# A change to a kernel

A Trainium2 kernel in raw Bass. Each change is traced through the code before it is run; then its result is given, and at the end why.

## The inputs

From the reference program:

~~~python
kernel_name = 'mk_dlrm_tower_d1_rec_r8_5a60a1'
~~~

The reference program's inputs, by name, type and shape:

~~~text
r_dense_proj: float32 [512, 128]
ids: int32 [512, 26]
tbl_0: float32 [1250, 128]
tbl_1: float32 [12500, 128]
tbl_2: float32 [1000, 128]
tbl_3: float32 [1000, 128]
tbl_4: float32 [1250, 128]
tbl_5: float32 [1250, 128]
tbl_6: float32 [1000, 128]
tbl_7: float32 [1000, 128]
tbl_8: float32 [1000, 128]
tbl_9: float32 [12500, 128]
tbl_10: float32 [125000, 128]
tbl_11: float32 [12500, 128]
tbl_12: float32 [1250, 128]
tbl_13: float32 [12500, 128]
tbl_14: float32 [12500, 128]
tbl_15: float32 [12500, 128]
tbl_16: float32 [1250, 128]
tbl_17: float32 [12500, 128]
tbl_18: float32 [12500, 128]
tbl_19: float32 [1000, 128]
tbl_20: float32 [1250, 128]
tbl_21: float32 [1000, 128]
tbl_22: float32 [1250, 128]
tbl_23: float32 [1000, 128]
tbl_24: float32 [1250, 128]
tbl_25: float32 [1000, 128]
W_top1: float32 [607, 512]
b_top1: float32 [512]
W_top2: float32 [512, 256]
b_top2: float32 [256]
W_top3: float32 [256, 1]
~~~

## The kernel

This version passes the check below.

~~~python
from contextlib import ExitStack
import concourse.bass as bass
from concourse import mybir
F32 = mybir.dt.float32
F32R = mybir.dt.float32r
I32 = mybir.dt.int32
ALU = mybir.AluOpType
ACT = mybir.ActivationFunctionType
P = 128
TILES = 4
D = 128
FEATURES = 26
VECS = FEATURES + 1
NPAIRS = VECS * (VECS - 1) // 2
S = 4
QUAD = P // S
GROUPS = P // S
UNIT = 8
UNITS = GROUPS // UNIT
GBANKS = 2
HID1, HID2 = 512, 256
HP = 125
ROUNDS = [[2], [3], [6, 7], [8, 19], [21, 23], [0, 4], [5, 12], [25]]
NK = [8, 8, 8, 8, 8, 10, 10, 8]
NR = len(ROUNDS)
WIDE = 2
ONEHOT = [f for fs in ROUNDS for f in fs]
FIRST_OF = [sum(len(fs) for fs in ROUNDS[:r]) for r in range(NR)]
NH = len(ONEHOT)
MAXK = max(NK)
GATHERED = [f for f in range(FEATURES) if f not in ONEHOT]
BATCHES = [GATHERED[0:4], GATHERED[4:7], GATHERED[7:10], GATHERED[10:13]]
NB = len(BATCHES)
MAXB = max(len(b) for b in BATCHES)
PIECE = 2
PIECES = [(r, i) for r in range(NR) for i in range(NK[r] // PIECE)]
TSLOTS = 3
PSLOTS = 3
HOTS = PIECE * PSLOTS
GSLOTS = 6
AFTER_HOT = {(0, 1, 0): 7, (0, 1, 2): 11, (0, 2, 1): 15}
AFTER_GRAM = {(3, 1, 0): 1, (3, 1, 1): 2, (3, 1, 2): 3, (3, 2, 0): 4, (3, 2, 1): 5, (3, 2, 2): 6, (3, 3, 0): 7,
              (3, 3, 1): 8}
FBANKS = 4
WARM_UPS = 18
SLOT_OF = [0] + [f + 1 for f in GATHERED] + [f + 1 for f in ONEHOT]
FIRST_GATHERED = 1
FIRST_HOT = 1 + len(GATHERED)
HALF = VECS // 2
PAIR_COLS = HALF + 1
THIRDS = 3
THIRD = VECS // THIRDS
KROWS = THIRD * PAIR_COLS
def order_of_work():
    def gram(t, *units):
        return [("gram", t, u) for u in units]
    def batch(t, i):
        return [("batch", t, i)]
    def hot(r):
        return [("hot", r)]
    out = hot(0) + hot(1) + hot(2) + [("dense",)] + batch(0, 0) + hot(3) + batch(0, 1) + batch(0, 2)
    out += hot(4) + batch(0, 3) + hot(5) + batch(1, 0) + batch(1, 1) + hot(6) + batch(1, 2) + batch(1, 3)
    out += hot(7) + batch(2, 0) + gram(0, 0, 1, 2, 3) + batch(2, 1)
    out += gram(1, 0) + batch(2, 2) + [("turn", 0)] + gram(1, 1) + [("l1", 0)] + gram(1, 2) + [("h1t", 0)]
    out += batch(2, 3) + gram(1, 3) + [("l2", 0)] + gram(2, 0) + [("turn", 1)] + batch(3, 0) + gram(2, 1)
    out += [("l1", 1)] + gram(2, 2) + [("h1t", 1)] + batch(3, 1) + gram(2, 3) + [("l2", 1)] + batch(3, 2)
    out += [("turn", 2)] + batch(3, 3) + gram(3, 0) + [("l1", 2)] + gram(3, 1) + [("h1t", 2)] + gram(3, 2)
    out += [("l2", 2)] + gram(3, 3) + [("turn", 3), ("l1", 3), ("h1t", 3), ("l2", 3)]
    return out
STEPS = order_of_work()
FILLS = []
for step in STEPS:
    if step[0] == "hot":
        FILLS += [("fill", FIRST_OF[step[1]] + k) for k in range(len(ROUNDS[step[1]]))]
    elif step[0] in ("dense", "batch"):
        FILLS.append(step)
FILL_OF = {s: i for i, s in enumerate(FILLS)}
assert sorted(FILLS) == sorted([("dense",)] + [("fill", o) for o in range(NH)]
                               + [("batch", t, i) for t in range(TILES) for i in range(NB)])
LAST_FILL = [max(i for i, s in enumerate(FILLS) if s[0] != "batch" or s[1] == t) for t in range(TILES)]
BY_DVE = [s[0] == "batch" and i > FILL_OF["fill", NH - 1] for i, s in enumerate(FILLS)]
L2_BANK = FBANKS - 1
BANK_OF = [i % FBANKS if i <= FILL_OF["fill", NH - 1] else (i - FILL_OF["fill", NH - 1]) % (FBANKS - 1)
           for i in range(len(FILLS))]
FORMER = [max([j for j in range(i) if BANK_OF[j] == BANK_OF[i]], default=None) for i in range(len(FILLS))]
LAST_IN_L2 = max(i for i in range(len(FILLS)) if BANK_OF[i] == L2_BANK)
LANDS = [16 * sum(len(BATCHES[m % NB]) for m in range(n % GSLOTS, n + 1, GSLOTS)) for n in range(TILES * NB)]
def piece(r, i):
    return PIECES.index((r, i))
BC_LANDS = [16 * (r // TSLOTS + 1) for r in range(NR)]
TABLE_LANDS = [32 * sum(len(ROUNDS[m]) for m in range(r % TSLOTS, r + 1, TSLOTS)) for r in range(NR)]
def build(nc, ins, out):
    tables = [ins[f"tbl_{f}"] for f in range(FEATURES)]
    W1, W2 = ins["W_top1"], ins["W_top2"]
    assert all(tables[f].shape[0] == HP * NK[r] for r in range(NR) for f in ROUNDS[r])
    with ExitStack() as ctx:
        def sb(name, shape, dt):
            return ctx.enter_context(nc.sbuf_tensor(name, shape, dt))
        def sem(name):
            return ctx.enter_context(nc.semaphore(name))
        vec = sb("vec", [P, TILES, P, QUAD], F32)
        gathered = sb("gathered", [P, GSLOTS, MAXB, D], F32)
        dense = sb("dense", [P, TILES, D], F32)
        dense_t = sb("dense_t", [P, TILES, P], F32)
        ids_sb = sb("ids_sb", [P, TILES, FEATURES], I32)
        ident = sb("ident", [P, P], F32)
        row_id8_i = sb("row_id8_i", [P, 8], I32)
        row_id8 = sb("row_id8", [P, 8], F32)
        row_id10_i = sb("row_id10_i", [P, 10], I32)
        row_id10 = sb("row_id10", [P, 10], F32)
        tab_raw = sb("tab_raw", [P, TSLOTS, WIDE, MAXK * D], F32)
        ids_bc = sb("ids_bc", [P, TSLOTS, WIDE, TILES * P], I32)
        tab_hi = sb("tab_hi", [P, PSLOTS, WIDE, PIECE * D], F32R)
        tab_lo = sb("tab_lo", [P, PSLOTS, WIDE, PIECE * D], F32R)
        hot = sb("hot", [P, HOTS, WIDE, TILES * P], F32R)
        w1_raw = sb("w1_raw", [P, THIRDS, HID1], F32)
        w1_hi = sb("w1_hi", [P, THIRDS, HID1], F32R)
        w1_lo = sb("w1_lo", [P, THIRDS, HID1], F32R)
        w1_dense = sb("w1_dense", [P, HID1], F32)
        w1_second = sb("w1_second", [P, HID1], F32)
        w2_sb = sb("w2_sb", [P, 4, HID2], F32)
        b2_sb = sb("b2_sb", [1, HID2], F32)
        ones = sb("ones", [1, P], F32)
        ones_r = sb("ones_r", [1, P], F32R)
        b2_hi = sb("b2_hi", [1, HID2], F32R)
        b2_lo = sb("b2_lo", [1, HID2], F32R)
        w3_bc = sb("w3_bc", [P, HID2], F32)
        second = sb("second", [P, PAIR_COLS], I32)
        pairs = sb("pairs", [P, 2, PAIR_COLS, GROUPS], F32)
        by_sample = sb("by_sample", [P, 2, QUAD, PAIR_COLS], F32)
        turned_hi = sb("turned_hi", [P, 2, THIRDS, P], F32R)
        turned_lo = sb("turned_lo", [P, 2, THIRDS, P], F32R)
        h1 = sb("h1", [P, HID1], F32)
        h1t = sb("h1t", [P, 4, P], F32)
        y = sb("y", [P, TILES], F32)
        fill_ps = ctx.enter_context(nc.psum_tensor("fill_ps", [P, FBANKS, 512], F32))
        gram_ps = ctx.enter_context(nc.psum_tensor("gram_ps", [P, GBANKS, 512], F32))
        l1_ps = ctx.enter_context(nc.psum_tensor("l1_ps", [P, HID1], F32))
        turn_ps = ctx.enter_context(nc.psum_tensor("turn_ps", [P, 4, P], F32))
        l2_out = fill_ps[:, L2_BANK, 0:HID2]
        ids_landed = sem("ids_landed")
        dense_landed = sem("dense_landed")
        w1_landed = [sem(f"w1_landed{k}") for k in range(THIRDS)]
        dense_w1_landed = sem("dense_w1_landed")
        w2_landed = sem("w2_landed")
        w3_landed = sem("w3_landed")
        b2_landed = sem("b2_landed")
        second_landed = sem("second_landed")
        first_half_landed = sem("first_half_landed")
        table_landed = [sem(f"table_landed{i}") for i in range(TSLOTS)]
        bc_landed = [sem(f"bc_landed{i}") for i in range(TSLOTS)]
        batch_landed = [sem(f"batch_landed{i}") for i in range(GSLOTS)]
        ident_zeroed = sem("ident_zeroed")
        ident_made = sem("ident_made")
        row_ids_made = sem("row_ids_made")
        row_ids_cast = sem("row_ids_cast")
        pads_zeroed = sem("pads_zeroed")
        pairs_zeroed = sem("pairs_zeroed")
        bias_rows_set = sem("bias_rows_set")
        ones_set = sem("ones_set")
        tab_hi_made = sem("tab_hi_made")
        tab_lo_made = sem("tab_lo_made")
        hot_made = sem("hot_made")
        piece_used = sem("piece_used")
        fill_made = sem("fill_made")
        dense_turned = sem("dense_turned")
        fill_copied_act = sem("fill_copied_act")
        fill_copied_dve = sem("fill_copied_dve")
        gram_made = sem("gram_made")
        first_taken = sem("first_taken")
        second_taken = sem("second_taken")
        by_sample_made = sem("by_sample_made")
        turned = sem("turned")
        turned_hi_made = sem("turned_hi_made")
        turned_lo_made = sem("turned_lo_made")
        w1_summed = sem("w1_summed")
        w1_hi_made = sem("w1_hi_made")
        w1_lo_made = sem("w1_lo_made")
        b2_split = sem("b2_split")
        l1_made = sem("l1_made")
        h1_made = sem("h1_made")
        h1t_made = sem("h1t_made")
        h1t_copied = sem("h1t_copied")
        l2_made = sem("l2_made")
        y_made = sem("y_made")
        out_written = sem("out_written")
        def fill_copy(copy, step, bank):
            src = fill_ps[:, bank, :]
            if step[0] == "fill":
                return copy(vec[:, :, :, FIRST_HOT + step[1]].rearrange("p t (g s) -> p t g s", s=S),
                            src.rearrange("p (s g t) -> p t g s", t=TILES, s=S))
            if step[0] == "dense":
                return copy(vec[:, :, :, 0].rearrange("p t (g s) -> p t g s", s=S),
                            src.rearrange("p (t s g) -> p t g s", t=TILES, s=S))
            n = len(BATCHES[step[2]])
            first = FIRST_GATHERED + sum(len(b) for b in BATCHES[:step[2]])
            return copy(vec[:, step[1], :, first:first + n].rearrange("p (g s) n -> p g s n", s=S),
                        src[:, 0:n * P].rearrange("p (n s g) -> p g s n", n=n, s=S))
        def wait_copied(eng, i):
            n = sum(BY_DVE[:i + 1])
            eng.wait_ge(fill_copied_act, i + 1 - n)
            if n:
                eng.wait_ge(fill_copied_dve, n)
        def wait_piece_used(eng, c):
            r, i = PIECES[c]
            if i == NK[r] // PIECE - 1:
                eng.wait_ge(fill_made, FILL_OF["fill", FIRST_OF[r] + len(ROUNDS[r]) - 1] + 1)
            else:
                eng.wait_ge(piece_used, c + 1 - r)
        def gram_block(i, columns):
            return gram_ps[:, i % GBANKS, 0:UNIT * VECS].rearrange("p (g a) -> p a g", g=UNIT)[:, columns, :]
        def pair_block(t, u, columns):
            return pairs[:, t % 2, columns, UNIT * u:UNIT * (u + 1)]
        block = ctx.enter_context(nc.Block())
        @block.sync
        def _(sp):
            def load_tables(r):
                slot = r % TSLOTS
                if r >= TSLOTS:
                    sp.wait_ge(hot_made, PIECE * (piece(r - TSLOTS, 0) + NK[r - TSLOTS] // PIECE))
                n = len(ROUNDS[r])
                own_ids = ins["ids_hot"][FIRST_OF[r]:FIRST_OF[r] + n, :].rearrange("(o n) q -> o (n q)", o=1)
                sp.dma_start(ids_bc[:, slot, 0:n, :].rearrange("p n q -> p (n q)"),
                             own_ids.to_broadcast([P, n * TILES * P])).then_inc(bc_landed[slot], 16)
                if r >= TSLOTS:
                    sp.wait_ge(tab_lo_made, piece(r - TSLOTS, 0) + NK[r - TSLOTS] // PIECE)
                for k, f in enumerate(ROUNDS[r]):
                    src = tables[f].rearrange("(p k) d -> p (k d)", p=HP)
                    first = NK[0] // 2 * D if r == 0 else 0
                    for a, b in ((0, 112), (112, HP)):
                        sp.dma_start(tab_raw[a:b, slot, k, first:NK[r] * D], src[a:b, first:]) \
                            .then_inc(table_landed[slot], 16)
            sp.dma_start(ids_sb[:], ins["ids"].rearrange("(q t) f -> q t f", t=TILES)).then_inc(ids_landed, 16)
            for r in range(NR):
                load_tables(r)
                if r == TSLOTS - 1:
                    sp.dma_start(dense[:], ins["r_dense_proj"].rearrange("(q t) d -> q t d", t=TILES)) \
                        .then_inc(dense_landed, 16)
                if r == NR - 2:
                    for k in range(THIRDS):
                        sp.dma_start(w1_raw[:, k, :], ins["w1_pairs"][k]).then_inc(w1_landed[k], 16)
            sp.dma_start(w1_dense[:], W1[0:D, :]).then_inc(dense_w1_landed, 16)
            sp.dma_start(w1_second[:], W1[D + NPAIRS:D + NPAIRS + D, :]).then_inc(dense_w1_landed, 16)
            sp.dma_start(second[:], ins["second"]).then_inc(second_landed, 16)
            sp.dma_start(w2_sb[:], W2.rearrange("(k p) n -> p k n", p=P)).then_inc(w2_landed, 16)
            sp.dma_start(b2_sb[:], ins["b_top2"].rearrange("(a n) -> a n", a=1)).then_inc(b2_landed, 16)
            sp.dma_start(w3_bc[:], ins["W_top3"].rearrange("n o -> o n").to_broadcast([P, HID2])) \
                .then_inc(w3_landed, 16)
            sp.wait_ge(y_made, TILES)
            sp.dma_start(out.rearrange("(q t) o -> q (t o)", t=TILES), y[:]).then_inc(out_written, 16)
            sp.wait_ge(out_written, 16)
        @block.gpsimd
        def _(pool):
            nc.gpsimd.iota(row_id8_i[:], pattern=[[1, 8]], base=0, channel_multiplier=8).then_inc(row_ids_made, 1)
            nc.gpsimd.iota(row_id10_i[:], pattern=[[1, 10]], base=0, channel_multiplier=10) \
                .then_inc(row_ids_made, 1)
            nc.gpsimd.memset(ident[:], 0.0).then_inc(ident_zeroed, 1)
            pool.wait_ge(ident_zeroed, 1)
            nc.gpsimd.affine_select(out=ident[:], in_=ident[:], compare_op=ALU.not_equal, fill=1.0, base=0,
                                    pattern=[[-1, P]], channel_multiplier=1).then_inc(ident_made, 1)
            pool.wait_ge(ids_landed, 16)
            for t in range(TILES):
                for i in range(NB):
                    n = t * NB + i
                    if n >= GSLOTS:
                        pool.wait_ge(fill_made, FILL_OF["batch", (n - GSLOTS) // NB, (n - GSLOTS) % NB] + 1)
                    for j, f in enumerate(BATCHES[i]):
                        if (t, i, j) in AFTER_HOT:
                            pool.wait_ge(hot_made, AFTER_HOT[t, i, j])
                        if (t, i, j) in AFTER_GRAM:
                            pool.wait_ge(gram_made, AFTER_GRAM[t, i, j])
                        pool.indirect_dma_start(
                            out=gathered[:, n % GSLOTS, j, :], out_offset=None, in_=tables[f],
                            in_offset=bass.IndirectOffsetOnAxis(ap=ids_sb[:, t, f:f + 1], axis=0),
                        ).then_inc(batch_landed[n % GSLOTS], 16)
        @block.scalar
        def _(act):
            half = NK[0] // 2 * D
            for a, b in ((0, 112), (112, HP)):
                act.dma_start(tab_raw[a:b, 0, 0, 0:half],
                              tables[ONEHOT[0]].rearrange("(p k) d -> p (k d)", p=HP)[a:b, 0:half]) \
                    .then_inc(first_half_landed, 16)
            def split_piece(c):
                r, i = PIECES[c]
                if r == 0 and i == 0:
                    act.wait_ge(first_half_landed, 32)
                elif i == (NK[r] // PIECE // 2 if r == 0 else 0):
                    act.wait_ge(table_landed[r % TSLOTS], TABLE_LANDS[r])
                if c >= PSLOTS:
                    wait_piece_used(act, c - PSLOTS)
                n = len(ROUNDS[r])
                nc.scalar.copy(tab_hi[0:HP, c % PSLOTS, 0:n, :],
                               tab_raw[0:HP, r % TSLOTS, 0:n, PIECE * D * i:PIECE * D * (i + 1)]) \
                    .then_inc(tab_hi_made, 1)
            def copy_fill(i):
                act.wait_ge(fill_made, i + 1)
                if FILLS[i] == ("dense",):
                    nc.scalar.copy(dense_t[:], fill_ps[:, BANK_OF[i], :].rearrange("p (t q) -> p t q", t=TILES)) \
                        .then_inc(dense_turned, 1)
                fill_copy(nc.scalar.copy, FILLS[i], BANK_OF[i]).then_inc(fill_copied_act, 1)
            for c in range(PSLOTS):
                split_piece(c)
            for step in STEPS:
                kind = step[0]
                if kind == "hot":
                    r = step[1]
                    for i in range(NK[r] // PIECE - 1):
                        if piece(r, i) + PSLOTS < len(PIECES):
                            split_piece(piece(r, i) + PSLOTS)
                    for k in range(len(ROUNDS[r])):
                        copy_fill(FILL_OF["fill", FIRST_OF[r] + k])
                    if piece(r, NK[r] // PIECE - 1) + PSLOTS < len(PIECES):
                        split_piece(piece(r, NK[r] // PIECE - 1) + PSLOTS)
                    if r >= NR - THIRDS:
                        k = r - (NR - THIRDS)
                        act.wait_ge(w1_landed[k], 16)
                        nc.scalar.copy(w1_hi[:, k, :], w1_raw[:, k, :]).then_inc(w1_hi_made, 1)
                elif step in FILL_OF and not BY_DVE[FILL_OF[step]]:
                    copy_fill(FILL_OF[step])
                elif kind == "gram":
                    _, t, u = step
                    i = UNITS * t + u
                    act.wait_ge(gram_made, i + 1)
                    if i == 0:
                        act.wait_ge(pairs_zeroed, 1)
                    if t >= 2 and u == 0:
                        act.wait_ge(by_sample_made, t - 1)
                    nc.scalar.copy(pair_block(t, u, slice(0, PAIR_COLS)), gram_block(i, slice(HALF, VECS))) \
                        .then_inc(first_taken, 1)
                elif kind == "turn":
                    t = step[1]
                    act.wait_ge(turned, t + 1)
                    if t == 0:
                        act.wait_ge(bias_rows_set, 2)
                    if t >= 2:
                        act.wait_ge(l1_made, t - 1)
                    nc.scalar.copy(turned_hi[0:KROWS, t % 2, :, :], turn_ps[0:KROWS, 0:THIRDS, :]) \
                        .then_inc(turned_hi_made, 1)
                elif kind == "l1":
                    t = step[1]
                    act.wait_ge(l1_made, t + 1)
                    if t >= 1:
                        act.wait_ge(h1t_made, t)
                    nc.scalar.activation(h1[:], l1_ps[:], ACT.Relu).then_inc(h1_made, 1)
                elif kind == "h1t":
                    t = step[1]
                    act.wait_ge(h1t_made, t + 1)
                    if t >= 1:
                        act.wait_ge(l2_made, t)
                    nc.scalar.copy(h1t[:], turn_ps[:]).then_inc(h1t_copied, 1)
        @block.vector
        def _(dve):
            dve.wait_ge(row_ids_made, 2)
            nc.vector.tensor_copy(row_id8[:], row_id8_i[:]).then_inc(row_ids_cast, 1)
            nc.vector.tensor_copy(row_id10[:], row_id10_i[:]).then_inc(row_ids_cast, 1)
            nc.vector.memset(vec[:, :, :, VECS:QUAD], 0.0).then_inc(pads_zeroed, 1)
            dve.wait_ge(row_ids_cast, 2)
            for c, (r, i) in enumerate(PIECES):
                row_id, n, slot = row_id8 if NK[r] == 8 else row_id10, len(ROUNDS[r]), r % TSLOTS
                if i == 0:
                    dve.wait_ge(bc_landed[slot], BC_LANDS[r])
                if c >= PSLOTS:
                    wait_piece_used(dve, c - PSLOTS)
                for k in range(PIECE):
                    j = PIECE * i + k
                    nc.vector.tensor_scalar(hot[0:HP, (PIECE * c + k) % HOTS, 0:n, :], ids_bc[0:HP, slot, 0:n, :],
                                            row_id[0:HP, j:j + 1], None, ALU.is_equal).then_inc(hot_made, 1)
                dve.wait_ge(tab_hi_made, c + 1)
                nc.vector.tensor_tensor(tab_lo[0:HP, c % PSLOTS, 0:n, :],
                                        tab_raw[0:HP, slot, 0:n, PIECE * D * i:PIECE * D * (i + 1)],
                                        tab_hi[0:HP, c % PSLOTS, 0:n, :].bitcast(F32), ALU.subtract) \
                    .then_inc(tab_lo_made, 1)
            nc.vector.memset(pairs[:], 0.0).then_inc(pairs_zeroed, 1)
            nc.vector.memset(turned_hi[96:P, :, :, :].bitcast(F32), 1.0).then_inc(bias_rows_set, 1)
            nc.vector.memset(turned_lo[96:P, :, :, :].bitcast(F32), 0.0).then_inc(bias_rows_set, 1)
            nc.vector.memset(ones[:], 1.0).then_inc(ones_set, 1)
            dve.wait_ge(dense_w1_landed, 32)
            nc.vector.tensor_tensor(w1_dense[:], w1_dense[:], w1_second[:], ALU.add).then_inc(w1_summed, 1)
            dve.wait_ge(ones_set, 1)
            dve.wait_ge(b2_landed, 16)
            nc.vector.tensor_copy(ones_r[:], ones[:]).then_inc(b2_split, 1)
            nc.vector.tensor_copy(b2_hi[:], b2_sb[:]).then_inc(b2_split, 1)
            dve.wait_ge(b2_split, 2)
            nc.vector.tensor_tensor(b2_lo[:], b2_sb[:], b2_hi[:].bitcast(F32), ALU.subtract).then_inc(b2_split, 1)
            for k in range(THIRDS):
                dve.wait_ge(w1_hi_made, k + 1)
                nc.vector.tensor_tensor(w1_lo[:, k, :], w1_raw[:, k, :], w1_hi[:, k, :].bitcast(F32),
                                        ALU.subtract).then_inc(w1_lo_made, 1)
            dve.wait_ge(second_landed, 16)
            for step in STEPS:
                kind = step[0]
                if step in FILL_OF and BY_DVE[FILL_OF[step]]:
                    i = FILL_OF[step]
                    dve.wait_ge(fill_made, i + 1)
                    fill_copy(nc.vector.tensor_copy, step, BANK_OF[i]).then_inc(fill_copied_dve, 1)
                elif kind == "gram":
                    _, t, u = step
                    i = UNITS * t + u
                    dve.wait_ge(first_taken, i + 1)
                    nc.vector.copy_predicated(pair_block(t, u, slice(0, HALF)),
                                              second[:, 0:HALF].unsqueeze(2).to_broadcast([P, HALF, UNIT]),
                                              gram_block(i, slice(0, HALF))).then_inc(second_taken, 1)
                    if u == UNITS - 1:
                        dve.wait_ge(second_taken, i + 1)
                        if t >= 2:
                            dve.wait_ge(turned, t - 1)
                        nc.vector.transpose(by_sample[:, t % 2, :, :].rearrange("p n a -> p a n"),
                                            pairs[:, t % 2, :, :]) \
                            .then_inc(by_sample_made, 1)
                elif kind == "turn":
                    t = step[1]
                    dve.wait_ge(turned_hi_made, t + 1)
                    if t == 0:
                        dve.wait_ge(bias_rows_set, 2)
                    if t >= 2:
                        dve.wait_ge(l1_made, t - 1)
                    nc.vector.tensor_tensor(turned_lo[0:KROWS, t % 2, :, :], turn_ps[0:KROWS, 0:THIRDS, :],
                                            turned_hi[0:KROWS, t % 2, :, :].bitcast(F32), ALU.subtract) \
                        .then_inc(turned_lo_made, 1)
                elif kind == "l2":
                    t = step[1]
                    dve.wait_ge(l2_made, t + 1)
                    if t == 0:
                        dve.wait_ge(w3_landed, 16)
                    nc.vector.scalar_tensor_tensor(out=l2_out, in0=l2_out, scalar=0.0,
                                                   in1=w3_bc[:], op0=ALU.max, op1=ALU.mult,
                                                   accum_out=y[:, t:t + 1]).then_inc(y_made, 1)
        @block.tensor
        def _(pe):
            pe.wait_ge(ident_made, 1)
            for _ in range(WARM_UPS):
                nc.tensor.transpose(turn_ps[:, 0, :], ident[:], ident[:])
            for step in STEPS:
                kind = step[0]
                if kind == "hot":
                    r = step[1]
                    n, fills = len(ROUNDS[r]), [FILL_OF["fill", FIRST_OF[r] + k] for k in range(len(ROUNDS[r]))]
                    for i in range(NK[r] // PIECE):
                        c, last_piece = piece(r, i), i == NK[r] // PIECE - 1
                        for f in range(n):
                            if i == 0 and FORMER[fills[f]] is not None:
                                wait_copied(pe, FORMER[fills[f]])
                            into = fill_ps[:, BANK_OF[fills[f]], :]
                            for k in range(PIECE):
                                if f == 0:
                                    pe.wait_ge(hot_made, PIECE * c + k + 1)
                                    pe.wait_ge(tab_lo_made, c + 1)
                                first, last = i == 0 and k == 0, last_piece and k == PIECE - 1
                                one_hot = hot[0:HP, (PIECE * c + k) % HOTS, f, :]
                                nc.tensor.matmul(into, tab_hi[0:HP, c % PSLOTS, f, k * D:(k + 1) * D], one_hot,
                                                 start=first, stop=False)
                                used = nc.tensor.matmul(into, tab_lo[0:HP, c % PSLOTS, f, k * D:(k + 1) * D],
                                                        one_hot, start=False, stop=last)
                            if last_piece:
                                used.then_inc(fill_made, 1)
                            elif f == n - 1:
                                used.then_inc(piece_used, 1)
                elif kind in ("dense", "batch"):
                    i = FILL_OF[step]
                    into = fill_ps[:, BANK_OF[i], :]
                    if FORMER[i] is not None:
                        wait_copied(pe, FORMER[i])
                    if kind == "dense":
                        pe.wait_ge(dense_landed, 16)
                        vectors = [dense[:, t, :] for t in range(TILES)]
                    else:
                        n = step[1] * NB + step[2]
                        pe.wait_ge(batch_landed[n % GSLOTS], LANDS[n])
                        vectors = [gathered[:, n % GSLOTS, j, :] for j in range(len(BATCHES[step[2]]))]
                    for j, v in enumerate(vectors):
                        last = nc.tensor.transpose(into[:, j * P:(j + 1) * P], v, ident[:])
                    last.then_inc(fill_made, 1)
                elif kind == "gram":
                    _, t, u = step
                    i = UNITS * t + u
                    if i == 0:
                        pe.wait_ge(pads_zeroed, 1)
                    if u == 0:
                        wait_copied(pe, LAST_FILL[t])
                    if i >= GBANKS:
                        pe.wait_ge(second_taken, i - GBANKS + 1)
                    for g in range(UNIT):
                        for s in range(S):
                            own = vec[:, t, S * (UNIT * u + g) + s, :]
                            last = nc.tensor.matmul(
                                gram_ps[QUAD * s:QUAD * (s + 1), i % GBANKS, g * VECS:(g + 1) * VECS],
                                own, own[:, 0:VECS], start=True, stop=True)
                    last.then_inc(gram_made, 1)
                elif kind == "turn":
                    t = step[1]
                    pe.wait_ge(by_sample_made, t + 1)
                    if t >= 1:
                        pe.wait_ge(h1t_copied, t)
                    for k in range(THIRDS):
                        last = nc.tensor.transpose(turn_ps[0:KROWS, k, :],
                                                   by_sample[:, t % 2, THIRD * k:THIRD * (k + 1), :]
                                                   .rearrange("p n a -> p (n a)"), ident[:])
                    last.then_inc(turned, 1)
                elif kind == "l1":
                    t = step[1]
                    if t == 0:
                        pe.wait_ge(w1_summed, 1)
                        pe.wait_ge(dense_turned, 1)
                        pe.wait_ge(w1_hi_made, THIRDS)
                        pe.wait_ge(w1_lo_made, THIRDS)
                    else:
                        pe.wait_ge(h1_made, t)
                    nc.tensor.matmul(l1_ps[:], dense_t[:, t, :], w1_dense[:], start=True, stop=False)
                    pe.wait_ge(turned_hi_made, t + 1)
                    for k in range(THIRDS):
                        nc.tensor.matmul(l1_ps[:], turned_hi[:, t % 2, k, :], w1_hi[:, k, :], start=False, stop=False)
                        nc.tensor.matmul(l1_ps[:], turned_hi[:, t % 2, k, :], w1_lo[:, k, :], start=False, stop=False)
                    pe.wait_ge(turned_lo_made, t + 1)
                    for k in range(THIRDS):
                        last = nc.tensor.matmul(l1_ps[:], turned_lo[:, t % 2, k, :], w1_hi[:, k, :], start=False,
                                                stop=(k == THIRDS - 1))
                    last.then_inc(l1_made, 1)
                elif kind == "h1t":
                    t = step[1]
                    pe.wait_ge(h1_made, t + 1)
                    pe.wait_ge(turned_lo_made, t + 1)
                    for k in range(4):
                        last = nc.tensor.transpose(turn_ps[:, k, :], h1[:, k * P:(k + 1) * P], ident[:])
                    last.then_inc(h1t_made, 1)
                elif kind == "l2":
                    t = step[1]
                    if t == 0:
                        pe.wait_ge(b2_split, 3)
                        pe.wait_ge(w2_landed, 16)
                        wait_copied(pe, LAST_IN_L2)
                    else:
                        pe.wait_ge(y_made, t)
                    nc.tensor.matmul(l2_out, ones_r[:], b2_hi[:], start=True, stop=False)
                    nc.tensor.matmul(l2_out, ones_r[:], b2_lo[:], start=False, stop=False)
                    pe.wait_ge(h1t_copied, t + 1)
                    for k in range(4):
                        last = nc.tensor.matmul(l2_out, h1t[:, k, :], w2_sb[:, k, :],
                                                start=False, stop=(k == 3))
                    last.then_inc(l2_made, 1)
def takes_second(n, k):
    return k < HALF and k < n <= k + HALF
def second_columns(np):
    own = np.zeros((QUAD, PAIR_COLS), np.int32)
    for n in range(VECS):
        for k in range(PAIR_COLS):
            own[n, k] = takes_second(n, k)
    return np.tile(own, (S, 1))
def pair_rows(np, w1, b1):
    laid = np.zeros((THIRDS, P, w1.shape[1]), w1.dtype)
    row_of = {}
    for m in range(VECS):
        for n in range(m + 1, VECS):
            row_of[m, n] = D + len(row_of)
    for n in range(VECS):
        for k in range(PAIR_COLS):
            m = k if takes_second(n, k) else k + HALF
            if 1 <= (n - m) % VECS <= HALF:
                a, b = sorted((SLOT_OF[m], SLOT_OF[n]))
                laid[n // THIRD, PAIR_COLS * (n % THIRD) + k] = w1[row_of.pop((a, b))]
    assert not row_of
    laid[0, KROWS] = b1
    return laid
def kernel(**inputs):
    import numpy as np
    import concourse.bacc as bacc
    from concourse.bass_utils import run_bass_kernel_spmd as run
    nc = bacc.Bacc("TRN2", target_bir_lowering=False, num_devices=1)
    arrays, aps = {}, {}
    laid_out = {name: np.ascontiguousarray(a) for name, a in inputs.items()}
    laid_out["ids_hot"] = np.ascontiguousarray(laid_out["ids"][:, ONEHOT].T)
    laid_out["w1_pairs"] = pair_rows(np, laid_out["W_top1"], laid_out["b_top1"])
    laid_out["second"] = second_columns(np)
    for name, a in laid_out.items():
        arrays[f"in_{name}"] = a
        aps[name] = nc.dram_tensor(f"in_{name}", a.shape, mybir.dt.from_np(a.dtype), kind="ExternalInput").ap()
    out = nc.dram_tensor("out_y", (TILES * P, 1), F32, kind="ExternalOutput").ap()
    build(nc, aps, out)
    r = run(nc, [arrays], core_ids=[0])
    return r.results[0]["out_y"]
~~~

## The check

Each version is built for the chip and then run in the instruction-level simulator with its race detector on. The run must end, and the outputs must be finite and agree with the reference within bounds. A version can fail by a data race, a semaphore race, a deadlock, NaN or inf, wrong values, a read of memory that it has not written, or a refusal by the build. The simulator fills memory that was never written with NaN and refuses most reads of bytes that still belong to an earlier tile.

## Change 1, to the kernel above

~~~diff
--- before.py
+++ after.py
@@ -20,8 +20,8 @@
 GBANKS = 2
 HID1, HID2 = 512, 256
 HP = 125
-ROUNDS = [[2], [3], [6, 7], [8, 19], [21, 23], [0, 4], [5, 12], [25]]
-NK = [8, 8, 8, 8, 8, 10, 10, 8]
+ROUNDS = [[2], [3], [6], [7, 8], [19, 21], [23, 25], [0, 4], [5, 12]]
+NK = [8, 8, 8, 8, 8, 8, 10, 10]
 NR = len(ROUNDS)
 WIDE = 2
 ONEHOT = [f for fs in ROUNDS for f in fs]
@@ -42,7 +42,7 @@
 AFTER_GRAM = {(3, 1, 0): 1, (3, 1, 1): 2, (3, 1, 2): 3, (3, 2, 0): 4, (3, 2, 1): 5, (3, 2, 2): 6, (3, 3, 0): 7,
               (3, 3, 1): 8}
 FBANKS = 4
-WARM_UPS = 18
+WARM_UPS = 16
 SLOT_OF = [0] + [f + 1 for f in GATHERED] + [f + 1 for f in ONEHOT]
 FIRST_GATHERED = 1
 FIRST_HOT = 1 + len(GATHERED)
@@ -63,9 +63,9 @@
     out += hot(7) + batch(2, 0) + gram(0, 0, 1, 2, 3) + batch(2, 1)
     out += gram(1, 0) + batch(2, 2) + [("turn", 0)] + gram(1, 1) + [("l1", 0)] + gram(1, 2) + [("h1t", 0)]
     out += batch(2, 3) + gram(1, 3) + [("l2", 0)] + gram(2, 0) + [("turn", 1)] + batch(3, 0) + gram(2, 1)
-    out += [("l1", 1)] + gram(2, 2) + [("h1t", 1)] + batch(3, 1) + gram(2, 3) + [("l2", 1)] + batch(3, 2)
-    out += [("turn", 2)] + batch(3, 3) + gram(3, 0) + [("l1", 2)] + gram(3, 1) + [("h1t", 2)] + gram(3, 2)
-    out += [("l2", 2)] + gram(3, 3) + [("turn", 3), ("l1", 3), ("h1t", 3), ("l2", 3)]
+    out += [("l1", 1)] + gram(2, 2) + [("h1t", 1)] + batch(3, 1) + batch(3, 2) + gram(2, 3) + batch(3, 3)
+    out += [("l2", 1), ("turn", 2)] + gram(3, 0) + [("l1", 2)] + gram(3, 1) + [("h1t", 2)] + gram(3, 2, 3)
+    out += [("l2", 2), ("turn", 3), ("l1", 3), ("h1t", 3), ("l2", 3)]
     return out
 STEPS = order_of_work()
 FILLS = []
@@ -78,10 +78,11 @@
 assert sorted(FILLS) == sorted([("dense",)] + [("fill", o) for o in range(NH)]
                                + [("batch", t, i) for t in range(TILES) for i in range(NB)])
 LAST_FILL = [max(i for i, s in enumerate(FILLS) if s[0] != "batch" or s[1] == t) for t in range(TILES)]
-BY_DVE = [s[0] == "batch" and i > FILL_OF["fill", NH - 1] for i, s in enumerate(FILLS)]
+BY_DVE = [i >= FILL_OF["fill", NH - 1] for i in range(len(FILLS))]
 L2_BANK = FBANKS - 1
-BANK_OF = [i % FBANKS if i <= FILL_OF["fill", NH - 1] else (i - FILL_OF["fill", NH - 1]) % (FBANKS - 1)
-           for i in range(len(FILLS))]
+LAST_HOT = FILL_OF["fill", NH - 1]
+FREED = [b for b in [(LAST_HOT + 1 + k) % FBANKS for k in range(FBANKS)] if b != L2_BANK]
+BANK_OF = [i % FBANKS if i <= LAST_HOT else FREED[(i - LAST_HOT - 1) % len(FREED)] for i in range(len(FILLS))]
 FORMER = [max([j for j in range(i) if BANK_OF[j] == BANK_OF[i]], default=None) for i in range(len(FILLS))]
 LAST_IN_L2 = max(i for i in range(len(FILLS)) if BANK_OF[i] == L2_BANK)
 LANDS = [16 * sum(len(BATCHES[m % NB]) for m in range(n % GSLOTS, n + 1, GSLOTS)) for n in range(TILES * NB)]
@@ -121,9 +122,6 @@
         w2_sb = sb("w2_sb", [P, 4, HID2], F32)
         b2_sb = sb("b2_sb", [1, HID2], F32)
         ones = sb("ones", [1, P], F32)
-        ones_r = sb("ones_r", [1, P], F32R)
-        b2_hi = sb("b2_hi", [1, HID2], F32R)
-        b2_lo = sb("b2_lo", [1, HID2], F32R)
         w3_bc = sb("w3_bc", [P, HID2], F32)
         second = sb("second", [P, PAIR_COLS], I32)
         pairs = sb("pairs", [P, 2, PAIR_COLS, GROUPS], F32)
@@ -146,7 +144,7 @@
         w3_landed = sem("w3_landed")
         b2_landed = sem("b2_landed")
         second_landed = sem("second_landed")
-        first_half_landed = sem("first_half_landed")
+        first_piece_landed = sem("first_piece_landed")
         table_landed = [sem(f"table_landed{i}") for i in range(TSLOTS)]
         bc_landed = [sem(f"bc_landed{i}") for i in range(TSLOTS)]
         batch_landed = [sem(f"batch_landed{i}") for i in range(GSLOTS)]
@@ -176,7 +174,6 @@
         w1_summed = sem("w1_summed")
         w1_hi_made = sem("w1_hi_made")
         w1_lo_made = sem("w1_lo_made")
-        b2_split = sem("b2_split")
         l1_made = sem("l1_made")
         h1_made = sem("h1_made")
         h1t_made = sem("h1t_made")
@@ -226,11 +223,10 @@
                     sp.wait_ge(tab_lo_made, piece(r - TSLOTS, 0) + NK[r - TSLOTS] // PIECE)
                 for k, f in enumerate(ROUNDS[r]):
                     src = tables[f].rearrange("(p k) d -> p (k d)", p=HP)
-                    first = NK[0] // 2 * D if r == 0 else 0
+                    first = PIECE * D if r == 0 else 0
                     for a, b in ((0, 112), (112, HP)):
                         sp.dma_start(tab_raw[a:b, slot, k, first:NK[r] * D], src[a:b, first:]) \
                             .then_inc(table_landed[slot], 16)
-            sp.dma_start(ids_sb[:], ins["ids"].rearrange("(q t) f -> q t f", t=TILES)).then_inc(ids_landed, 16)
             for r in range(NR):
                 load_tables(r)
                 if r == TSLOTS - 1:
@@ -258,6 +254,12 @@
             pool.wait_ge(ident_zeroed, 1)
             nc.gpsimd.affine_select(out=ident[:], in_=ident[:], compare_op=ALU.not_equal, fill=1.0, base=0,
                                     pattern=[[-1, P]], channel_multiplier=1).then_inc(ident_made, 1)
+            pool.wait_ge(ident_made, 1)
+            nc.gpsimd.memset(turned_hi[96:P, :, :, :].bitcast(F32), 1.0).then_inc(bias_rows_set, 1)
+            pool.wait_ge(bias_rows_set, 1)
+            nc.gpsimd.memset(turned_lo[96:P, :, :, :].bitcast(F32), 0.0).then_inc(bias_rows_set, 1)
+            nc.gpsimd.memset(ones[:], 1.0).then_inc(ones_set, 1)
+            pool.wait_ge(bias_rows_set, 2)
             pool.wait_ge(ids_landed, 16)
             for t in range(TILES):
                 for i in range(NB):
@@ -275,16 +277,16 @@
                         ).then_inc(batch_landed[n % GSLOTS], 16)
         @block.scalar
         def _(act):
-            half = NK[0] // 2 * D
             for a, b in ((0, 112), (112, HP)):
-                act.dma_start(tab_raw[a:b, 0, 0, 0:half],
-                              tables[ONEHOT[0]].rearrange("(p k) d -> p (k d)", p=HP)[a:b, 0:half]) \
-                    .then_inc(first_half_landed, 16)
+                act.dma_start(tab_raw[a:b, 0, 0, 0:PIECE * D],
+                              tables[ONEHOT[0]].rearrange("(p k) d -> p (k d)", p=HP)[a:b, 0:PIECE * D]) \
+                    .then_inc(first_piece_landed, 16)
+            act.dma_start(ids_sb[:], ins["ids"].rearrange("(q t) f -> q t f", t=TILES)).then_inc(ids_landed, 16)
             def split_piece(c):
                 r, i = PIECES[c]
                 if r == 0 and i == 0:
-                    act.wait_ge(first_half_landed, 32)
-                elif i == (NK[r] // PIECE // 2 if r == 0 else 0):
+                    act.wait_ge(first_piece_landed, 32)
+                elif i == (1 if r == 0 else 0):
                     act.wait_ge(table_landed[r % TSLOTS], TABLE_LANDS[r])
                 if c >= PSLOTS:
                     wait_piece_used(act, c - PSLOTS)
@@ -308,7 +310,8 @@
                         if piece(r, i) + PSLOTS < len(PIECES):
                             split_piece(piece(r, i) + PSLOTS)
                     for k in range(len(ROUNDS[r])):
-                        copy_fill(FILL_OF["fill", FIRST_OF[r] + k])
+                        if not BY_DVE[FILL_OF["fill", FIRST_OF[r] + k]]:
+                            copy_fill(FILL_OF["fill", FIRST_OF[r] + k])
                     if piece(r, NK[r] // PIECE - 1) + PSLOTS < len(PIECES):
                         split_piece(piece(r, NK[r] // PIECE - 1) + PSLOTS)
                     if r >= NR - THIRDS:
@@ -354,6 +357,7 @@
             nc.vector.tensor_copy(row_id8[:], row_id8_i[:]).then_inc(row_ids_cast, 1)
             nc.vector.tensor_copy(row_id10[:], row_id10_i[:]).then_inc(row_ids_cast, 1)
             nc.vector.memset(vec[:, :, :, VECS:QUAD], 0.0).then_inc(pads_zeroed, 1)
+            nc.vector.memset(pairs[:], 0.0).then_inc(pairs_zeroed, 1)
             dve.wait_ge(row_ids_cast, 2)
             for c, (r, i) in enumerate(PIECES):
                 row_id, n, slot = row_id8 if NK[r] == 8 else row_id10, len(ROUNDS[r]), r % TSLOTS
@@ -370,18 +374,10 @@
                                         tab_raw[0:HP, slot, 0:n, PIECE * D * i:PIECE * D * (i + 1)],
                                         tab_hi[0:HP, c % PSLOTS, 0:n, :].bitcast(F32), ALU.subtract) \
                     .then_inc(tab_lo_made, 1)
-            nc.vector.memset(pairs[:], 0.0).then_inc(pairs_zeroed, 1)
-            nc.vector.memset(turned_hi[96:P, :, :, :].bitcast(F32), 1.0).then_inc(bias_rows_set, 1)
-            nc.vector.memset(turned_lo[96:P, :, :, :].bitcast(F32), 0.0).then_inc(bias_rows_set, 1)
-            nc.vector.memset(ones[:], 1.0).then_inc(ones_set, 1)
+            dve.wait_ge(fill_made, LAST_HOT + 1)
+            fill_copy(nc.vector.tensor_copy, FILLS[LAST_HOT], BANK_OF[LAST_HOT]).then_inc(fill_copied_dve, 1)
             dve.wait_ge(dense_w1_landed, 32)
             nc.vector.tensor_tensor(w1_dense[:], w1_dense[:], w1_second[:], ALU.add).then_inc(w1_summed, 1)
-            dve.wait_ge(ones_set, 1)
-            dve.wait_ge(b2_landed, 16)
-            nc.vector.tensor_copy(ones_r[:], ones[:]).then_inc(b2_split, 1)
-            nc.vector.tensor_copy(b2_hi[:], b2_sb[:]).then_inc(b2_split, 1)
-            dve.wait_ge(b2_split, 2)
-            nc.vector.tensor_tensor(b2_lo[:], b2_sb[:], b2_hi[:].bitcast(F32), ALU.subtract).then_inc(b2_split, 1)
             for k in range(THIRDS):
                 dve.wait_ge(w1_hi_made, k + 1)
                 nc.vector.tensor_tensor(w1_lo[:, k, :], w1_raw[:, k, :], w1_hi[:, k, :].bitcast(F32),
@@ -525,13 +521,13 @@
                 elif kind == "l2":
                     t = step[1]
                     if t == 0:
-                        pe.wait_ge(b2_split, 3)
+                        pe.wait_ge(ones_set, 1)
+                        pe.wait_ge(b2_landed, 16)
                         pe.wait_ge(w2_landed, 16)
                         wait_copied(pe, LAST_IN_L2)
                     else:
                         pe.wait_ge(y_made, t)
-                    nc.tensor.matmul(l2_out, ones_r[:], b2_hi[:], start=True, stop=False)
-                    nc.tensor.matmul(l2_out, ones_r[:], b2_lo[:], start=False, stop=False)
+                    nc.tensor.matmul(l2_out, ones[:], b2_sb[:], start=True, stop=False)
                     pe.wait_ge(h1t_copied, t + 1)
                     for k in range(4):
                         last = nc.tensor.matmul(l2_out, h1t[:, k, :], w2_sb[:, k, :],
~~~

### Trace

1. The hunks, in order.
- ROUNDS and NK are regrouped into rounds of sizes 1,1,1,2,2,2,2,2, and WARM_UPS goes from 18 to 16.
- STEPS: the tail order of batch(3,2), batch(3,3), l2(1), turn(2), gram(3,2..3) and l2(2) changes.
- BY_DVE, LAST_HOT, FREED and BANK_OF: the last hot fill goes to the vector engine, and the bank rotation changes.
- `ones_r`, `b2_hi`, `b2_lo` and `b2_split` are removed. `first_half_landed` becomes `first_piece_landed`.
- Round 0's split point becomes PIECE*D. The `ids_sb` load moves to the scalar queue.
- The memsets of `turned_hi`, `turned_lo` and `ones` move to gpsimd.
- The scalar engine skips the last hot fill. The `pairs` memset moves earlier. The vector engine copies LAST_HOT before the w1 work.
- The layer-2 bias becomes one F32 matmul of `ones` and `b2_sb`.

2. Tables. ONEHOT is now 2,3,6,7,8,19,21,23,25,0,4,5,12: 13 features, the same set as before. Features 0,4,5,12 still have NK 10 and 25 still has 8, so the assert on `HP * NK[r]` is met as before. GATHERED stays at 13, in batches of 4,3,3,3. PIECES is 6*4+2*5 = 34. `ids_hot`, SLOT_OF and `pair_rows` all derive from ONEHOT, so slot and weight row move together.

3. Fill numbering.
- hot0=0, hot1=1, hot2=2, dense=3, batch(0,0)=4, hot3=5,6, batch(0,1)=7, batch(0,2)=8.
- hot4=9,10, batch(0,3)=11, hot5=12,13, batch(1,0)=14, batch(1,1)=15, hot6=16,17, batch(1,2)=18, batch(1,3)=19.
- hot7=20,21, batch(2,0..3)=22..25, batch(3,0..3)=26..29. The total is 30 = 1+13+16.
- LAST_HOT=21 uses bank 1. FREED is built from 2,3,0,1 without 3, giving [2,0,1], so 22→2, 23→0, 24→1, 28→2, 29→0. FORMER: 22→18, 23→20, 24→21, 28→25, 29→26.

4. Is any bank overwritten before its copy? For fill 24, `wait_copied(pe, 21)` has n=1, so it waits for act≥21 and dve≥1. The scalar engine copies exactly fills 0..20 (21 increments), and the vector engine's first copy is 21. For fill 23, former 20 gives act≥21, dve 0. For fill 22, former 18 gives act≥19. LAST_IN_L2=19 gives act≥20, so layer 2 enters bank 3 after its last copy. Fill 20 (bank 0) and fill 21 (bank 1) are copied by two engines at once, in different banks. PE writes bank 2 then. No same-bank pair remains open.

5. Is fill 21 copied twice, or never? In the vector STEPS loop, `step in FILL_OF` is tested with ("hot",7), which is not a key, so only the new explicit copy runs. The scalar loop skips it through `if not BY_DVE[...]`. Vector copies then follow 21,22,...,29, matching the prefix counts. Gram(0,0) waits on LAST_FILL[0]=21, act≥21 and dve≥1, and thereby sees every column of `vec`. The copy has three free dimensions, as many as the batch copies on that engine have.

6. Can the vector engine's `wait_ge(fill_made, LAST_HOT + 1)` hang? Before fill 21, PE needs every `hot_made` and `tab_lo_made`, all issued earlier by the vector engine, and copies 16 and 17 by the scalar engine. The scalar engine in hot(5) waits on w1_landed[0]; SP issues that after load_tables(6), which needs only round 3's `hot_made` and `tab_lo_made`. In hot(7), the scalar engine splits pieces 32 and 33 after pieces 29 and 30 are used, and PE reaches those without the wait in question. Batches (1,2) and (1,3) need fills of batches (0,0) and (0,1) only. The wait is reachable.

7. Pieces. Non-last pieces up to c in round r number c+1-r, so the `piece_used` target holds for the new rounds. A middle trip: c=7 is round 1's last piece; its reuse at c=10 waits for fill_made≥2. Last trip: c=33 waits on piece 30, round 7, giving piece_used≥24; PE's non-last increments are 3*6+4*2=26, of which 30+1-7=24 come by piece 30. AFTER_HOT up to 15 is met in piece 7 of the vector loop, which needs only piece 4 used. Round 4's last fill needs batches (0,1) and (0,2), which those waits release in time.

8. Table landing. Round 0: scalar columns 0:256 signal `first_piece_landed` 32 from two DMAs, and SP columns 256:1024 signal table_landed[0] 32. `split_piece` waits for 32 at i=0, and at i=1 for TABLE_LANDS[0]=32. Piece 0 reads 0:256, piece 1 starts at 256: no gap. Slot 0 totals run 32, 96, 160; slot 1 the same; slot 2 runs 32, 96. The vector engine reads `tab_raw` only after `tab_hi_made`, downstream of those waits. Both full counts are waited for, as the Trainium skill's DMA page requires for landed data.

9. `ids_sb` is written by the scalar queue's DMA with `ids_landed` 16, and gpsimd still waits for 16 before its first gather. No other reader exists.

10. Gpsimd memsets. `bias_rows_set` rises to 1, is waited for, then rises to 2; all increments come from one engine. KROWS = 9*14 = 126, so rows 96..125 are rewritten by the scalar and vector engines, each after `wait_ge(bias_rows_set, 2)` at t=0. Both t%2 slots are covered by the memset. Row 126 keeps 1.0 against b1 in `laid[0, KROWS]`; row 127 is finite against zero. PE sees them through `turned_hi_made` and `turned_lo_made`. Targets are SBUF, written at F32 through the same bitcast, so the GPSIMD prohibition on PSUM in the Trainium skill's PSUM page is not touched.

11. Could removed waits expose layer 2? The lost ones are `ones_set`, `b2_landed` and `b2_split` on the vector engine and `b2_split` on PE. PE now has `wait_ge(ones_set, 1)` and `wait_ge(b2_landed, 16)`. The matmul is [1,128] by [1,256], both F32, 256 columns in one bank, with start=True, followed by F32 matmuls with start=False. No printed line still names the deleted tensors. The value is b2 at full precision.

12. The early `pairs` memset: the scalar engine's first pair write waits for `pairs_zeroed`, and the vector engine's predicated copy waits for `first_taken`, which follows it. That closes both writers.

13. The tail. PE, vector and scalar all follow the same STEPS.
- batch(3,2) is n=14 and needs gram_made 6; batch(3,3), n=15, needs 8. Preceding grams number 11 and 12.
- l2(1) needs y_made≥1 and h1t_copied≥2, both issued earlier; turn(2) needs by_sample_made≥3, from gram(2,3).
- h1t(2) on the scalar engine needs l2_made≥2: l2(1) precedes it on PE.
- Gram(3,3) needs second_taken≥14, and PE reaches l2(2) afterwards with y_made≥2.
- turn(3) needs h1t_copied≥3 and by_sample_made≥4; the vector engine makes the fourth at gram(3,3), before its own l2(2). The h1t(3) copy waits for l2_made≥3, so `h1t` is not overwritten early.
No cycle appears.

14. Weighing. Space shrinks, names are defined, and counts match. The riskiest new access is the vector engine's copy of fill 21 into `vec` beside the scalar engine's copy of fill 20; `wait_copied` with act≥21 and dve≥1 closes it for gram(0,0) and, by the same pair of counts, for bank 1's reuse. A remaining small doubt is a builder rule on gpsimd memset into float32r storage, about which the Trainium skill does not say anything. The forecast is a pass.

Verdict before the run: it passes the check (chance of passing: 91 in 100).

### Result

The version passed the check. It also gave the right result on a Trainium2 chip.

## Why change 1 passed

A near version failed with a data race:

~~~text
PsumBankConflict: PSUM bank conflict (core 0): Activation READ(fill_ps) and the earlier DVE READ(fill_ps) both use PSUM bank 1, partitions 0-31, and nothing orders them: the earlier instruction is DVE instruction #107 and engine Activation is only synchronized with DVE instructions through #106.
Prior Instruction I-684 : DVE TensorCopy wait:S[fill_made]>=22 out=[dt.float32@vec_set+8218:[[16384, 128], [32, 256]]] in=[dt.float32@fill_ps_set+514:[[2048, 128], [1, 2], [4, 32], [128, 4]]]  update:S[second_half_copied]++1
[cut]
~~~

From that version to this one (the hunks that bear on the fault; 3 others are left out):

~~~diff
--- before.py
+++ after.py
@@ -79,6 +79,5 @@
                                + [("batch", t, i) for t in range(TILES) for i in range(NB)])
 LAST_FILL = [max(i for i, s in enumerate(FILLS) if s[0] != "batch" or s[1] == t) for t in range(TILES)]
-BY_DVE = [s[0] == "batch" and i > FILL_OF["fill", NH - 1] for i, s in enumerate(FILLS)]
-HALF_TILES = TILES // 2
+BY_DVE = [i >= FILL_OF["fill", NH - 1] for i in range(len(FILLS))]
 L2_BANK = FBANKS - 1
 LAST_HOT = FILL_OF["fill", NH - 1]
@@ -184,9 +182,9 @@
         y_made = sem("y_made")
         out_written = sem("out_written")
-        def fill_copy(copy, step, bank, first=0, last=TILES):
+        def fill_copy(copy, step, bank):
             src = fill_ps[:, bank, :]
             if step[0] == "fill":
-                return copy(vec[:, first:last, :, FIRST_HOT + step[1]].rearrange("p t (g s) -> p t g s", s=S),
-                            src.rearrange("p (s g t) -> p t g s", t=TILES, s=S)[:, first:last])
+                return copy(vec[:, :, :, FIRST_HOT + step[1]].rearrange("p t (g s) -> p t g s", s=S),
+                            src.rearrange("p (s g t) -> p t g s", t=TILES, s=S))
             if step[0] == "dense":
                 return copy(vec[:, :, :, 0].rearrange("p t (g s) -> p t g s", s=S),
@@ -304,6 +300,5 @@
                     nc.scalar.copy(dense_t[:], fill_ps[:, BANK_OF[i], :].rearrange("p (t q) -> p t q", t=TILES)) \
                         .then_inc(dense_turned, 1)
-                fill_copy(nc.scalar.copy, FILLS[i], BANK_OF[i], 0, HALF_TILES if i == LAST_HOT else TILES) \
-                    .then_inc(fill_copied_act, 1)
+                fill_copy(nc.scalar.copy, FILLS[i], BANK_OF[i]).then_inc(fill_copied_act, 1)
             for c in range(PSLOTS):
                 split_piece(c)
@@ -316,5 +311,6 @@
                             split_piece(piece(r, i) + PSLOTS)
                     for k in range(len(ROUNDS[r])):
-                        copy_fill(FILL_OF["fill", FIRST_OF[r] + k])
+                        if not BY_DVE[FILL_OF["fill", FIRST_OF[r] + k]]:
+                            copy_fill(FILL_OF["fill", FIRST_OF[r] + k])
                     if piece(r, NK[r] // PIECE - 1) + PSLOTS < len(PIECES):
                         split_piece(piece(r, NK[r] // PIECE - 1) + PSLOTS)
@@ -380,6 +376,5 @@
                     .then_inc(tab_lo_made, 1)
             dve.wait_ge(fill_made, LAST_HOT + 1)
-            fill_copy(nc.vector.tensor_copy, FILLS[LAST_HOT], BANK_OF[LAST_HOT], HALF_TILES, TILES) \
-                .then_inc(second_half_copied, 1)
+            fill_copy(nc.vector.tensor_copy, FILLS[LAST_HOT], BANK_OF[LAST_HOT]).then_inc(fill_copied_dve, 1)
             dve.wait_ge(dense_w1_landed, 32)
             nc.vector.tensor_tensor(w1_dense[:], w1_dense[:], w1_second[:], ALU.add).then_inc(w1_summed, 1)
~~~

The easiest place to break is the hand-over of fill 21, the last one-hot fill, in PSUM bank 1. Here one engine reads it. `BY_DVE = [i >= FILL_OF["fill", NH - 1] ...]` gives it to the vector engine, and `if not BY_DVE[...]` keeps the scalar engine's `copy_fill` away. Meanwhile the scalar engine may still copy fill 20, but that lies in bank 0.

The near version split fill 21 by tiles. The scalar engine copied `0, HALF_TILES` and the vector engine copied `HALF_TILES, TILES`. Both waited only for `fill_made` to reach 22, so nothing ordered the two reads. The message names the vector read (I-684, `wait:S[fill_made]>=22`, update `second_half_copied`) against an Activation read of bank 1. The Activation instruction is cut, so it is likely the `copy_fill` of fill 21. Disjoint columns do not help. The message and the PSUM page give the same rule: two engines may not access one bank and quadrant at once, reads against reads included.

Later use is ordered too. Fill 24 reuses bank 1 and waits for `fill_copied_act` 21 and `fill_copied_dve` 1. `gram(0,0)` waits for the same counts before it reads `vec`. Bank 3 is left to layer 2 after fill 19. The bias matmul has its own waits, `ones_set` and `b2_landed`.

The trace in hindsight. The forecast was right. Step 4 decided it: fills 20 and 21 are in banks 0 and 1, and the counts 21 and 1 guard bank 1's reuse.

Step 6 is false in "need fills of batches (0,0) and (0,1) only": on PE, fills 18 and 19 also wait for the copies of fills 14 and 15, that is batches (1,0) and (1,1).

Step 7 is false in "needs only piece 4 used": the fifteenth `hot_made` also stands behind `bc_landed` and `tab_hi_made` 7. Neither slip opens a cycle.

The result settles the doubt about the gpsimd memset over float32r storage: the build accepted it and the chip result was right.

To carry over. When a PSUM evacuation is moved to or shared with another engine, check that no two engines can read the same bank and quadrant unordered, even at disjoint columns, and that every later user is ordered after the copy of the engine that now copies, directly or through another engine's wait.
